# A change to a kernel

A Trainium2 kernel in raw Bass. Each change is traced through the code before it is run; then its result is given, and at the end why.

## The inputs

From the reference program:

~~~python
kernel_name = 'mk_decoder_preln_d1_seqx_r8_5bb291'
~~~

The reference program's inputs, by name, type and shape:

~~~text
x: float32 [8, 256, 128]
ctx_1024: float32 [8, 256, 128]
L0_attn_norm_w: float32 [128]
L0_attn_Wq: float32 [128, 1024]
L0_attn_Wkv: float32 [128, 2048]
L0_attn_Wout: float32 [1024, 128]
L0_attn_Wg: float32 [128, 16]
L0_ffn_Wg: float32 [128, 12]
L0_ffn_Wup: float32 [12, 128, 512]
L0_ffn_bup: float32 [12, 512]
L0_ffn_Wdown: float32 [12, 512, 128]
L0_ffn_bdown: float32 [12, 128]
~~~

## The kernel

This version passes the check below. Parts that the changes do not touch are left out, as marked.

~~~python
from contextlib import ExitStack
import numpy as np
import concourse.bass as bass
from concourse import mybir
F32 = mybir.dt.float32
F32R = mybir.dt.float32r
BF16 = mybir.dt.bfloat16
I32 = mybir.dt.int32
ALU = mybir.AluOpType
ACT = mybir.ActivationFunctionType
AX = mybir.AxisListType
P = 128
B, S, D = 8, 256, 128
T = S // P
NT = B * T
H, DH = 16, 64
PAIRS = H // 2
BLOCKS = 3
RH, RD = 16, 8
HALF = RH * RD * RD // 2
E, HID, TOPK = 12, 512, 3
HC = HID // P
N = B * S
SLOTS = 256
HALVES = SLOTS // P
UNITS = (N * TOPK + E * (P - 1)) // P
EARLY = -(-((B - 2) * S * TOPK - E * (SLOTS - 1)) // SLOTS)
SMALL = E - 1
LATE = -(-(UNITS - HALVES * EARLY - SMALL) // HALVES)
BIG = EARLY + LATE
TILES = BIG + SMALL
DEPTH = 6
CAP = N + SLOTS
PAD = S + SLOTS
ROWS = E * CAP + SLOTS
ROW = D + 2
SKIP = 1 << 20
FOUT = 4
SCALE = DH ** -0.5
NEG = -3.0e38
FOUND = 3.0e38
LN_EPS = 1e-5
RMS_EPS = float(np.finfo(np.float32).eps)
MAGIC = float(0x5F3759DF)
MAX8 = 8
LGW = E + MAX8
def retention_tables():
    half = RD // 2
    base = (np.arange(0, RD, 2, dtype=np.float32) + np.float32(0.4 * RD)) / np.float32(1.4 * RD)
# ... lines 50 to 55 left out
    sign = np.tile([-1.0, 1.0], half)
# ... lines 57 to 61 left out
    return np.stack(out).reshape(4, T, P, D).transpose(2, 0, 1, 3).astype(np.float32).copy()
def bc(ap, dim, n):
    shape = list(ap.shape)
    return ap.unsqueeze(dim).broadcast_to(shape[:dim] + [n] + shape[dim:])
def decoder(nc, x, ctx, norm_w, wq, wkv, wout, wg, f_wg, f_wup, f_bup, f_wdown, f_bdown, tables, out):
    with ExitStack() as stack:
        def sb(name, shape, dt=F32):
            return stack.enter_context(nc.sbuf_tensor(name, shape, dt))
        def bank(name):
            return stack.enter_context(nc.psum_tensor(name, [P, 512], F32))
        def sem(name):
            return stack.enter_context(nc.semaphore(name))
        x_all = sb("x_all", [P, NT, D])
        wq_sb = sb("wq_sb", [P, H * DH])
        wkv_sb = sb("wkv_sb", [P, 2 * H * DH])
# ... lines 77 to 109 left out
        p_sb = sb("p_sb", [P, 2, 2, BLOCKS * P])
        pT = sb("pT", [P, 2, 2, (BLOCKS + 1) * P])
# ... lines 112 to 116 left out
        x2b = sb("x2b", [P, T, D])
# ... lines 118 to 125 left out
        ctx_b = sb("ctx_b", [P, T, D])
# ... lines 127 to 157 left out
        result_row = sb("result_row", [P, T, TOPK], I32)
        packed = sb("packed", [P, T, TOPK, ROW])
        padding = sb("padding", [P, PAD // P, ROW])
# ... lines 161 to 182 left out
        base = sb("base", [P, E + 1])
# ... lines 184 to 190 left out
        row_i = sb("row_i", [P, DEPTH, HALVES], I32)
        weight = sb("weight", [P, DEPTH, HALVES])
        bdn_sb = sb("bdn_sb", [P, E, D])
        with ExitStack() as first:
            def early(name, shape):
                return first.enter_context(nc.sbuf_tensor(name, shape, F32R))
            kv_hi, kv_lo = early("kv_hi", [P, T, 2, HALF]), early("kv_lo", [P, T, 2, HALF])
            wv_hi, wv_lo = early("wv_hi", [P, H * DH]), early("wv_lo", [P, H * DH])
            wqk_hi, wqk_lo = early("wqk_hi", [P, 2, H * DH]), early("wqk_lo", [P, 2, H * DH])
        hT = sb("hT", [P, 2, HC, SLOTS])
        y_in = sb("y_in", [P, TOPK * FOUT * D])
        y_sb = sb("y_sb", [P, DEPTH, HALVES, D])
        wup_hi = sb("wup_hi", [P, 2, HID], F32R)
        wup_lo = sb("wup_lo", [P, 2, HID], F32R)
        xgT_hi = sb("xgT_hi", [P, 2, SLOTS], F32R)
        xgT_lo = sb("xgT_lo", [P, 2, SLOTS], F32R)
        xg = sb("xg", [P, DEPTH, HALVES, ROW])
        sb("rest_of_early", [P, 512])
        y3 = [a[:, 0:TOPK * FOUT * D].rearrange("p (k n d) -> p k n d", k=TOPK, n=FOUT) for a in (
            wkv_sb, y_in,
            p_sb[:, :, :, :].rearrange("p a h k -> p (a h k)"), pT[:, :, :, :].rearrange("p a h k -> p (a h k)"))]
        kv_last = wkv_sb[:, :].rearrange("p (t a n) -> p t a n", t=T, a=2)
        spare = sb("spare", [P, 1])
        spare_p = sb("spare_p", [P, 3 + T * TOPK])
        sc = stack.enter_context(nc.psum_tensor("sc", [P, 3, 512], F32))
        zb = bank("zb")
        tb = [bank("tb_a"), bank("tb_b")]
# ... lines 218 to 221 left out
        def halves(n):
            return HALVES if n < BIG else 1
        def results_before(n):
            return 16 * sum(halves(m) for m in range(n % DEPTH, n, DEPTH))
        def wup_one(n):
            return v_sb[:, n % 2, 0:HID // DH, :].rearrange("p h d -> p (h d)")
        def xgT_one(n):
            return v_sb[:, n % 2, HID // DH:HID // DH + P // DH, :].rearrange("p h d -> p (h d)")
        def place_of(n):
            if n < EARLY:
                return first_plan, n
            return (plan, n - EARLY) if n < BIG else (small_plan, n - BIG)
        def state_bank(b, half):
            return ob if b == B - 1 and half else xb
        def ffn_out(n):
            return ob if n > 1 and n % 2 == 0 else zb
        FIRST, OTHERS = slice(0, P), slice(P, H * DH)
        LAST_CHAIN = 3
        def score_bank(w, h):
            return 1 if h else 2 * w
        def score_place(w, h):
            return score_bank(w, h) - w
        ld_x, ld_xs, ld_wq, ld_wk, ld_wv, ld_wo, ld_n, ld_g, ld_tab, ld_bd, ld_ctx, ld_up, ld_dn, stored = (
            sem(n) for n in ("ld_x", "ld_xs", "ld_wq", "ld_wk", "ld_wv", "ld_wo", "ld_n", "ld_g", "ld_tab", "ld_bd", "ld_ctx", "ld_up", "ld_dn", "stored"))
        ld_e = [sem(f"ld_e{u}") for u in range(DEPTH)]
        scattered = [sem(f"scattered{u}") for u in range(DEPTH)]
        dispatched, padded, ld_y = sem("dispatched"), sem("padded"), [sem(f"ld_y{c}") for c in range(NT // FOUT)]
        consts = sem("consts")
        consts_v = sem("consts_v")
        tables_ready = sem("tables_ready")
        pe_bup, a_bup, a_wqk = sem("pe_bup"), sem("a_bup"), sem("a_wqk")
        stat1 = sem("stat1")
        pe_S, pe_T, pe_PV, pe_Z, pe_XT, pe_G, pe_V, pe_OUT, pe_RET, pe_XN, pe_LG = (
            sem(n) for n in ("pe_S", "pe_T", "pe_PV", "pe_Z", "pe_XT", "pe_G", "pe_V", "pe_OUT",
                             "pe_RET", "pe_XN", "pe_LG"))
        v_nm, v_split, v_xlo, v_rg, v_norm, v_V, v_x1, v_x2, v_xn2, v_ret, v_xc3, v_xn3, v_lg, v_dl, v_xrn, v_chain = (
            sem(n) for n in ("v_nm", "v_split", "v_xlo", "v_rg", "v_norm", "v_V", "v_x1", "v_x2", "v_xn2", "v_ret", "v_xc3", "v_xn3",
                             "v_lg", "v_dl", "v_xrn", "v_chain"))
        a_P, a_PA, a_qk, a_hi_wv, a_PT, a_V, a_xT, a_xN, a_ge, a_xn3T, a_el = (
            sem(n) for n in ("a_P", "a_PA", "a_qk", "a_hi_wv", "a_PT", "a_V", "a_xT", "a_xN", "a_ge", "a_xn3T", "a_el"))
        a_kv, v_kv = sem("a_kv"), sem("v_kv")
        p_kv, p_q, p_sum, p_ret, p_pack, p_keep, p_cell, p_chain = (
            sem(n) for n in ("p_kv", "p_q", "p_sum", "p_ret", "p_pack", "p_keep", "p_cell", "p_chain"))
        pe_CNT, v_hit, v_filled, v_slot, v_pad, v_first, v_plan, v_fin = (sem(n) for n in ("pe_CNT", "v_hit", "v_filled", "v_slot", "v_pad", "v_first", "v_plan", "v_fin"))
        f_row = sem("f_row")
        f_T, f_hi, f_w, f_xg, f_up, f_gelu, f_dn, f_y, f_out = (
            sem(n) for n in ("f_T", "f_hi", "f_w", "f_xg", "f_up", "f_gelu", "f_dn", "f_y", "f_out"))
        xs = nc.dram_tensor("tokens_by_expert", (ROWS, ROW), F32, kind="Internal").ap()
        ys = nc.dram_tensor("results_by_token", (TOPK * N, D), F32, kind="Internal").ap()
        def at(b, per, k):
            if isinstance(b, tuple):
                return b[0] * per + (b[1] * per + k)
            return b * per + k
        def wait(eng, s, value):
            if not isinstance(value, int) or value > 0:
                eng.wait_ge(s, value)
        def back(b):
            return (b[0], b[1] - 1) if isinstance(b, tuple) else b - 1
        def after(b):
            return (b[0], b[1] + 1) if isinstance(b, tuple) else b + 1
        def tile_of(b, t):
            return (b[0] * T + (b[1] * T + t)) if isinstance(b, tuple) else b * T + t
        def lagged(cur, prev, s, lag):
            b = cur if s >= lag else prev
            if b is None:
                return None
            return b, (s - lag) % PAIRS
        block = stack.enter_context(nc.Block())
        @block.sync
        def _(sp):
            x_v = x.rearrange("b (t p) d -> p (b t) d", p=P)
            sp.dma_start(x_all[:, 0:T, :], x_v[:, 0:T, :]).then_inc(ld_x, 16)
            sp.dma_start(wkv_sb[:, 0:H * DH], wkv[:, 0:H * DH]).then_inc(ld_wk, 16)
            sp.dma_start(wkv_sb[:, H * DH:], wkv[:, H * DH:]).then_inc(ld_wv, 16)
            sp.dma_start(x_all[:, T:NT, :], x_v[:, T:NT, :]).then_inc(ld_xs, 16)
            sp.dma_start(tab[:, :, :, :], tables).then_inc(ld_tab, 16)
            sp.dma_start(ctx_b[:, :, :], ctx[0].rearrange("(t p) d -> p t d", p=P)).then_inc(ld_ctx, 16)
            sp.dma_start(wout_sb[:, :, :], wout.rearrange("(c p) d -> p c d", p=P)).then_inc(ld_wo, 16)
            sp.dma_start(fwg_sb[:, :], f_wg).then_inc(ld_wo, 16)
            sp.dma_start(bup_rows[:, :], f_bup.rearrange("e (c p) -> (e c) p", p=P)).then_inc(ld_wo, 16)
            sp.dma_start(bdn_sb[:, :, :], f_bdown.rearrange("(a e) d -> a e d", a=1).broadcast_to([P, E, D])).then_inc(ld_bd, 16)
            sp.dma_start(wup_all[:, :, :], f_wup.rearrange("e d n -> d e n")).then_inc(ld_up, 16)
            for e in range(E):
                sp.dma_start(wdn_all[:, e, :, :], f_wdown[e].rearrange("(c p) d -> p c d", p=P)).then_inc(ld_dn, 16)
            ctx_v = ctx.rearrange("b (t p) d -> b p t d", p=P)
            with sp.Fori(0, B - 1) as i:
                sp.wait_ge(p_kv, at((i, 1), T, 0))
                sp.dma_start(ctx_b[:, :, :], ctx_v[bass.ds(i + 1, 1)].rearrange("a p t d -> p (a t) d")).then_inc(ld_ctx, 16)
            def load(n):
                u = n % DEPTH
                table, k = place_of(n)
                if n >= DEPTH:
                    sp.wait_ge(f_row, n - DEPTH + 1)
                if n - DEPTH >= BIG:
                    sp.wait_ge(f_T, n - DEPTH + 1)
                r = sp.value_load(table[0:1, 0, k:k + 1], min_val=0, max_val=E * CAP)
                if n == 0:
                    sp.wait_ge(pe_Z, B * PAIRS)
                    sp.wait_ge(dispatched, (1 + (B - 2) * T * TOPK) * 16)
                if n == EARLY:
                    sp.wait_ge(dispatched, (1 + B * T * TOPK) * 16)
                sp.dma_start(xg[:, u, 0:halves(n), :], xs[bass.ds(r, halves(n) * P), :].rearrange("(a p) w -> p a w", p=P)).then_inc(ld_e[u], 16)
            sp.wait_ge(v_first, 1)
            for n in range(DEPTH):
                load(n)
            sp.wait_ge(v_pad, 1)
            with sp.Fori(0, E) as i:
                r = sp.value_load(pad_row[0:1, bass.ds(i, 1)], min_val=0, max_val=E * CAP - PAD)
                sp.dma_start(xs[bass.ds(r, PAD), :].rearrange("(a p) w -> p a w", p=P), padding[:, :, :]).then_inc(padded, 16)
            for n in range(DEPTH, EARLY):
                load(n)
            sp.wait_ge(v_plan, 1)
            for n in range(EARLY, TILES):
                if n == BIG - 1:
                    sp.wait_ge(v_plan, 2)
                load(n)
            sp.wait_ge(v_plan, 3)
            reached = [sp.value_load(landed[0:1, u:u + 1], min_val=results_before(BIG + (u - BIG) % DEPTH),
                                     max_val=results_before(TILES + (u - TILES) % DEPTH)) for u in range(DEPTH)]
            for u in range(DEPTH):
                sp.wait_ge(scattered[u], reached[u])
            y_v = ys.rearrange("(k n p) d -> p k n d", k=TOPK, p=P)
            for c in range(NT // FOUT):
                for k in range(TOPK):
                    n = slice(c * FOUT, (c + 1) * FOUT)
                    sp.dma_start(y3[c][:, k, :, :], y_v[:, k, n, :]).then_inc(ld_y[c], 16)
            out_v = out.rearrange("b (t p) d -> p (b t) d", p=P)
            for c in range(NT // FOUT):
                n = slice(c * FOUT, (c + 1) * FOUT)
                sp.wait_ge(f_out, c + 1)
                sp.dma_start(out_v[:, n, :], x_all[:, n, :]).then_inc(stored, 16)
            sp.wait_ge(stored, 16 * (NT // FOUT))
            for u in range(DEPTH):
                sp.wait_ge(scattered[u], results_before(TILES + (u - TILES) % DEPTH))
        @block.gpsimd
        def _(pool):
            pool.memset(ident[:, :], 0.0).then_inc(p_chain, 1)
            pool.wait_ge(p_chain, 1)
            pool.affine_select(out=ident[:, :], in_=ident[:, :], compare_op=ALU.not_equal, fill=1.0, base=0,
                               pattern=[[-1, P]], channel_multiplier=1).then_inc(consts, 1)
            pool.memset(ident16[:, :], 0.0).then_inc(p_chain, 1)
            pool.memset(mask16[:, :, :], 0.0).then_inc(p_chain, 1)
            pool.memset(tri[:, :], 1.0).then_inc(p_chain, 1)
            pool.memset(tri16[:, :], 1.0).then_inc(p_chain, 1)
            pool.memset(upto[:, :, :], 1.0).then_inc(p_chain, 1)
            pool.wait_ge(p_chain, 6)
            pool.affine_select(out=ident16[:, :], in_=ident16[:, :], compare_op=ALU.not_equal, fill=1.0, base=0,
                               pattern=[[-1, P]], channel_multiplier=1).then_inc(consts, 1)
            pool.affine_select(out=mask16[:, :, :], in_=mask16[:, :, :], compare_op=ALU.is_ge, fill=NEG, base=0,
                               pattern=[[0, 2], [-1, P]], channel_multiplier=1).then_inc(consts, 1)
            for m in (tri, tri16):
                pool.affine_select(out=m[:, :], in_=m[:, :], compare_op=ALU.is_ge, fill=0.0, base=0,
                                   pattern=[[1, P]], channel_multiplier=-1).then_inc(consts, 1)
            exact = dict(allow_small_or_imprecise_dtypes=True)
            pool.iota(region[:, :], [[CAP, E]], base=0, channel_multiplier=0, **exact).then_inc(tables_ready, 1)
            pool.iota(steps256[:, :], [[SLOTS, N // SLOTS]], base=0, channel_multiplier=0, **exact).then_inc(tables_ready, 1)
            pool.iota(steps128[:, :], [[P, N // P]], base=0, channel_multiplier=0, **exact).then_inc(tables_ready, 1)
            pool.iota(tau[:, :], [[1, LATE]], base=0, channel_multiplier=0, **exact).then_inc(tables_ready, 1)
            pool.iota(result_row[:, :, :], [[P, T], [N, TOPK]], base=0, channel_multiplier=1).then_inc(tables_ready, 1)
            pool.memset(padding[:, :, 0:D], 0.0)
            pool.memset(padding[:, :, D + 1:ROW], 0.0).then_inc(tables_ready, 1)
            pool.iota(padding[:, :, D:D + 1].bitcast(I32), [[0, PAD // P], [0, 1]], base=SKIP, channel_multiplier=0).then_inc(tables_ready, 1)
            pool.affine_select(out=upto[:, :, :], in_=upto[:, :, :], compare_op=ALU.is_ge, fill=0.0, base=0,
                               pattern=[[1, E], [-1, E]], channel_multiplier=0).then_inc(tables_ready, 1)
            pool.wait_ge(tables_ready, 7)
            pool.dma_start(xs[E * CAP:ROWS, :].rearrange("(a p) w -> p a w", p=P), padding[:, 0:SLOTS // P, :]).then_inc(dispatched, 16)
            pool.memset(spare_p[:, :], 0.0).then_inc(p_cell, 1)
            pool.wait_ge(ld_tab, 16)
            pool.wait_ge(v_split, 5)
            LINKS = 3 + 1 + 3
            BASE = 6
            def rotate(b, link0, src, dst, which):
                c, s = tab[:, 2 * which], tab[:, 2 * which + 1]
                def pairs(a):
                    return a.rearrange("p t (n two) -> p t n two", two=2)
                pool.tensor_tensor(kq1[:, :, :], src[:, :, :], c, ALU.mult).then_inc(p_chain, 1)
                for a, o in ((0, 1), (1, 0)):
                    pool.tensor_tensor(pairs(kq2[:, :, :])[:, :, :, a], pairs(src[:, :, :])[:, :, :, o],
                                       pairs(s)[:, :, :, a], ALU.mult).then_inc(p_chain, 1)
                pool.wait_ge(p_chain, at(b, LINKS, BASE + link0 + 3))
                return pool.tensor_tensor(dst[:, :, :], kq1[:, :, :], kq2[:, :, :], ALU.add)
            def keys(b, at_b, link0):
                pool.wait_ge(ld_ctx, at(b, 16, 16))
                rotate(at_b, link0, ctx_b, kt, 1).then_inc(p_chain, 1)
            def outer(b):
                wait(pool, pe_RET, at(b, 4, 0))
                keys(b, b, 0)
                pool.wait_ge(p_chain, at(b, LINKS, BASE + 4))
                for t in range(T):
                    products(t, kv).then_inc(p_kv, 1)
            def products(t, into):
                k = kt[:, t, :].rearrange("p (h d) -> p h d", h=RH)
                v = ctx_b[:, t, :].rearrange("p (h e) -> p h e", h=RH)
                o = into[:, t, :, :].rearrange("p a (h d e) -> p (a h) d e", d=RD, e=RD)
                return pool.tensor_tensor(o, bc(k, 3, RD), bc(v, 2, RD), ALU.mult)
            def retained(b, t):
                for half in range(2):
                    pool.wait_ge(v_ret, at(b, 4, 2 * t + half + 1))
                    n = 2 * (2 * t + half)
                    q4, q2 = sum4[:, :, :], sum2[:, :, :]
                    pr = prod[:, half, :].rearrange("p (n d) -> p n d", d=RD)
                    pool.tensor_tensor(q4, pr[:, :, 0:4], pr[:, :, 4:8], ALU.add).then_inc(p_sum, 1)
                    pool.wait_ge(p_sum, at(b, 8, n + 1))
                    pool.tensor_tensor(q2, q4[:, :, 0:2], q4[:, :, 2:4], ALU.add).then_inc(p_sum, 1)
                    pool.wait_ge(p_sum, at(b, 8, n + 2))
                    pool.tensor_tensor(ret[:, t, half * 64:(half + 1) * 64], q2[:, :, 0], q2[:, :, 1], ALU.add).then_inc(p_ret, 1)
            def queries(b, link0=4):
                if b == B - 2:
                    pool.wait_ge(p_chain, at(b, LINKS, BASE + link0))
                pool.wait_ge(v_xn2, at(b, 1, 1))
                rotate(b, link0, xn2, qt, 0).then_inc(p_q, 1)
            def carry(n):
                return pool.tensor_tensor(spare_p[:, n:n + 1], tri[:, 0:1], tri[:, 0:1], ALU.mult)
            def pack(b):
                pool.wait_ge(v_xn3, at(b, 1, 1))
                wait(pool, dispatched, at(b, 16 * T * TOPK, 16))
                carry(0)
                for t in range(T):
                    ins = pool.tensor_copy(packed[:, t, :, 0:D], bc(xn3[:, t, :], 1, TOPK))
                ins.then_inc(p_pack, 1)
            def send(b, n):
                t, k = divmod(n, TOPK)
                pool.indirect_dma_start(
                    out=xs, out_offset=bass.IndirectOffsetOnAxis(ap=slot_i[:, t, k:k + 1], axis=0),
                    in_=packed[:, t, k, :], in_offset=None).then_inc(dispatched, 16)
            def begin(b):
                if b == B - 1:
                    pool.wait_ge(padded, E * 16)
                pool.wait_ge(v_slot, at(b, 1, 1))
                pool.wait_ge(p_pack, at(b, 1, 1))
                carry(1)
            def dispatch(b):
                begin(b)
                for n in range(T * TOPK):
                    send(b, n)
            def keep(b):
                pool.wait_ge(v_x2, at(b, 1, 1))
                carry(2)
                pool.tensor_copy(x_all[:, bass.ds(tile_of(b, 0), T), :], x2b[:, :, :]).then_inc(p_keep, 1)
            def first_half(b, cur):
                begin(b)
                send(b, 0)
                pool.wait_ge(v_norm, at(cur, PAIRS, 1))
                carry(4)
                send(b, 1)
                pool.wait_ge(v_nm, at(cur, PAIRS, 4))
                carry(5)
                send(b, 2)
            def batch(b, older):
                queries(b)
                if older is not None:
                    send(older, 3)
                for t in range(T):
                    retained(b, t)
                    if older is not None:
                        send(older, 4 + t)
                keep(b)
                pack(b)
                outer(after(b))
                first_half(b, after(after(b)))
            outer(0)
            batch(0, None)
            with pool.Fori(0, B - 3) as i:
# ... lines 485 to 487 left out
            send(B - 3, 3)
            retained(B - 2, 0)
            send(B - 3, 4)
            retained(B - 2, 1)
            send(B - 3, 5)
            products(0, kv_last).then_inc(p_kv, 1)
            keep(B - 2)
            products(1, kv_last).then_inc(p_kv, 1)
            pack(B - 2)
            def scatter(n):
                u = n % DEPTH
                pool.wait_ge(p_cell, n + 1)
                pool.wait_ge(f_y, n + 1)
                carry(3).then_inc(p_cell, 1)
                for a in range(halves(n)):
                    pool.indirect_dma_start(
                        out=ys, out_offset=bass.IndirectOffsetOnAxis(ap=row_i[:, u, a:a + 1], axis=0),
                        in_=y_sb[:, u, a, :], in_offset=None,
                        bounds_check=TOPK * N - 1, oob_is_err=False).then_inc(scattered[u], 16)
            begin(B - 2)
            for n in range(3):
                send(B - 2, n)
            queries(B - 1)
            send(B - 2, 3)
            retained(B - 1, 0)
            scatter(0)
            send(B - 2, 4)
            keep(B - 1)
            send(B - 2, 5)
            scatter(1)
            pack(B - 1)
            dispatch(B - 1)
            for n in range(2, TILES):
                scatter(n)
        @block.scalar
        def _(act):
# ... lines 524 to 526 left out
            def high_q(c):
                act.activation(wqk_hi[:, 0, c], wq_sb[:, c], ACT.Copy, scale=SCALE).then_inc(a_wqk, 1)
            def high_k(c):
                act.activation(wqk_hi[:, 1, c], wkv_sb[:, c], ACT.Copy).then_inc(a_wqk, 1)
            def xT_out(b):
                act.wait_ge(pe_XT, at(b, 1, 1))
                act.activation(xN[:, :], zb[:, S:2 * S], ACT.Copy, scale=normw_sb[:, 0:1])
                act.activation(xN_hi[:, :], zb[:, S:2 * S], ACT.Copy, scale=normw_sb[:, 0:1]).then_inc(a_xN, 1)
            def next_x(b):
                act.wait_ge(v_xlo, at(b, 1, 1))
                if b != 0:
                    act.wait_ge(pe_Z, at(back(b), PAIRS, PAIRS))
                act.activation(xT_hi[:, :], xN_hi[:, :], ACT.Copy)
                act.activation(xT_lo[:, :], xN_lo[:, :], ACT.Copy).then_inc(a_xT, 1)
            def qk_out(b, s):
                act.wait_ge(pe_Z, at(b, PAIRS, s + 1))
                act.activation(qk[:, :, :].rearrange("p h j -> p (h j)"), zb[:, :], ACT.Copy).then_inc(a_qk, 1)
            def probs(b, s):
                act.wait_ge(v_nm, at(b, PAIRS, s + 1))
                w = s % 2
                for h in (1, 0):
                    k, n = score_bank(w, h), score_place(w, h)
                    act.activation(p_sb[:, w, h, 0:P], sc[:, k, S:S + P], ACT.Exp, bias=nmx[:, w, 0, n:n + 1],
                                   accum_out=total[:, w, 0, h:h + 1])
                    act.activation(p_sb[:, w, h, P:3 * P], sc[:, k, 0:S], ACT.Exp, bias=nmx[:, w, 1, n:n + 1],
                                   accum_out=total[:, w, 1, h:h + 1]).then_inc(a_PA if h else a_P, 1)
            def pT_out(b, s):
                act.wait_ge(pe_T, at(b, PAIRS, s + 1))
                wait(act, v_norm, at(b, PAIRS, s - 1))
                for h in range(2):
                    ins = act.activation(pT[:, s % 2, h, :], tb[h][:, :], ACT.Copy)
                ins.then_inc(a_PT, 1)
            def v_out(b, n, src, t, half):
                act.wait_ge(pe_V, at(b, 4, n))
                act.activation(v_sb[:, t, half * 8:half * 8 + 8, 0:DH], src[:, :].rearrange("p (h d) -> p h d", h=8), ACT.Copy).then_inc(a_V, 1)
            def kv_high(b, t):
                act.wait_ge(p_kv, at(b, T, t + 1))
                act.activation(kv_hi[:, t, :, :], kv[:, t, :, :], ACT.Copy).then_inc(a_kv, 1)
# ... lines 565 to 623 left out
            def gelu(n):
                for j in range(2):
                    act.wait_ge(f_up, 2 * n + j + 1)
                    w = halves(n) * P
                    for m in range(2):
                        c = 2 * j + m
                        ins = act.activation(hT[:, n % 2, c, 0:w], ffn_up[n % 2][j][:, m * w:(m + 1) * w],
                                             ACT.Gelu, bias=bup_sb[:, bass.ds(expert[n], 1), c:c + 1].rearrange("p a c -> p (a c)"))
                    ins.then_inc(f_gelu, 1)
# ... lines 633 to 644 left out
            def tokens_high(n):
                act.wait_ge(f_T, n + 1)
                to = xgT_hi[:, n % 2, :] if n < BIG else xgT_one(n)
                act.activation(to, ffn_T[:, 0:halves(n) * P], ACT.Copy).then_inc(f_hi, 1)
            def tile(n):
                if n + 1 < TILES:
                    up_high(n + 1)
                    tokens_high(n + 1)
                gelu(n)
# ... lines 654 to 667 left out
            def x_T(b):
                pe.wait_ge(v_xrn, at(b, 1, 1))
                for t in range(T):
                    ins = pe.transpose(zb[:, S + t * P:S + (t + 1) * P], xrn[:, t, :], ident[:, :])
                ins.then_inc(pe_XT, 1)
            def split_product(o, lhs, rhs, last):
                for n, (l, m) in enumerate(((0, 0), (0, 1), (1, 0))):
                    ins = pe.matmul(o, lhs[l], rhs[m], start=(n == 0), stop=(last and n == 2), skip_group_check=True)
                return ins
# ... lines 677 to 737 left out
            def expert_biases():
                pe.wait_ge(ld_wo, 48)
                pe.wait_ge(a_V, 1)
                pe.transpose(xb[:, 0:E * HC], bup_rows[:, :], ident[0:E * HC, 0:E * HC]).then_inc(pe_bup, 1)
            def gates(b, older):
                if older is not None:
                    pe.wait_ge(v_lg, at(older, 1, 1))
                else:
                    pe.wait_ge(ld_g, 16)
                for t in range(T):
                    ins = pe.matmul(xb[:, 32 + t * H:32 + (t + 1) * H], xN[:, t * P:(t + 1) * P], wg_sb[:, :], start=True, stop=True)
                ins.then_inc(pe_G, 1)
# ... lines 750 to 798 left out
            def ffn_in(b):
                pe.wait_ge(v_xc3, at(b, 1, 1))
                pe.wait_ge(v_ret, at(b, 4, 4))
                for t in range(T):
                    ins = pe.transpose(xb[:, t * P:(t + 1) * P], xc3[:, t, :], ident[:, :])
                ins.then_inc(pe_XN, 1)
            def logits(b):
                pe.wait_ge(a_xn3T, at(b, 1, 1))
                for t in range(T):
                    ins = pe.matmul(xb[:, t * E:(t + 1) * E], xn3T[:, t * P:(t + 1) * P], fwg_sb[:, :], start=True, stop=True)
                ins.then_inc(pe_LG, 1)
            def counts(cur, b):
                pe.wait_ge(v_hit, at(b, 1, 1))
                if cur is not None:
                    pe.wait_ge(a_ge, at(cur, 1, 1))
                o = [xb[:, 64 + n * E:64 + (n + 1) * E] for n in range(3)]
                pe.matmul(o[0], tri16[:, :], hit16[:, 0, :], start=True, stop=True)
                pe.matmul(o[1], ones16[:, :], hit16[:, 0, :], start=True, stop=False)
                pe.matmul(o[1], tri16[:, :], hit16[:, 1, :], start=False, stop=True)
                pe.matmul(o[2], ones16[:, :], hit16[:, 0, :], start=True, stop=False)
                pe.matmul(o[2], ones16[:, :], hit16[:, 1, :], start=False, stop=True).then_inc(pe_CNT, 1)
# ... lines 820 to 854 left out
            def batch(cur, prev, nxt):
                for s in range(1, PAIRS):
                    step(cur, prev, nxt, None, s)
                step(nxt, cur, None, prev, 0)
# ... lines 859 to 944 left out
        def _(dve):
# ... lines 946 to 952 left out
            def rsqrt(link, out_, val, n):
                y, a, t = nwy[:, 0:n], nwa[:, 0:n], nwt[:, 0:n]
                link(dve.tensor_single_scalar(t.bitcast(I32), val.bitcast(I32), 1, ALU.logical_shift_right))
                link(dve.tensor_scalar(y.bitcast(I32), t.bitcast(I32), -1.0, MAGIC, ALU.mult, ALU.add))
                for k in range(3):
                    link(dve.scalar_tensor_tensor(a, y, -0.5, y, ALU.mult, ALU.mult))
                    link(dve.scalar_tensor_tensor(t, a, 1.0, val, ALU.mult, ALU.mult))
                    link(dve.scalar_tensor_tensor(y if k < 2 else out_, t, 1.5, y, ALU.add, ALU.mult))
            n1 = [0]
            def link1(ins):
                n1[0] += 1
                ins.then_inc(stat1, 1)
                dve.wait_ge(stat1, n1[0])
            def first_stats(a, z):
                for n in range(a, z):
                    ins = dve.bn_stats(st6[:, n, :], x_all[:, n, :])
                return ins
            def first_moments(a, z):
                for n in range(a, z):
                    ins = dve.bn_aggr(mv[:, n, :], st6[:, n, :])
                return ins
            def first_scale(a, z):
                link1(dve.tensor_scalar(ms[:, a:z], mv[:, a:z, 1], 1.0 + RMS_EPS, LN_EPS * RMS_EPS, ALU.mult, ALU.add))
                rsqrt(link1, rs1[:, a:z], ms[:, a:z], z - a)
# ... lines 977 to 980 left out
            CHAIN = 50
            sent = [0]
            def chain(i=None):
                def link(ins, carry=False):
                    sent[0] += 1
                    ins.then_inc(v_chain, 1)
                    dve.wait_ge(v_chain, sent[0] if i is None else i * CHAIN + sent[0])
                    if carry:
                        dve.memset(spare[:, :], 0.0)
                return link
            def norm_in(b):
                wait(dve, pe_XT, at(b, 1, 0))
                for t in range(T):
                    n = tile_of(b, t)
                    ins = dve.tensor_scalar(xrn[:, t, :], x_all[:, bass.ds(n, 1), :].rearrange("p a d -> p (a d)"),
                                            mv[:, bass.ds(n, 1), 0], rs1[:, bass.ds(n, 1)], ALU.subtract, ALU.mult)
                ins.then_inc(v_xrn, 1)
            def maxima(b, s):
                dve.wait_ge(pe_S, at(b, PAIRS, s + 1))
                w = s % 2
                dve.tensor_reduce(nmx[:, w, 0, :], sc[:, w:w + 2, S:S + P], AX.X, ALU.max, negate=True)
                dve.tensor_reduce(nmx[:, w, 1, :], sc[:, w:w + 2, 0:S], AX.X, ALU.max, negate=True).then_inc(v_nm, 1)
            def x_low(b):
                dve.wait_ge(a_xN, at(b, 1, 1))
                dve.tensor_tensor(xN_lo[:, :], xN[:, :], xN_hi[:, :], ALU.subtract).then_inc(v_xlo, 1)
            def ratio(b, s, link):
                if s == 0:
                    dve.wait_ge(a_ge, at(b, 1, 1))
                    link(dve.tensor_scalar(gate1[:, :, :], gexp[:, :, :], 1.0, None, ALU.add))
                    link(dve.reciprocal(gate[:, :, :], gate1[:, :, :]))
                dve.wait_ge(a_P, at(b, PAIRS, s + 1))
                link(dve.reciprocal(rr[:, :, :], total[:, s % 2, :, :]))
                dve.tensor_tensor(rg[:, s % 2, :, :].rearrange("p t (h d) -> p t h d", h=2), bc(rr[:, :, :], 3, DH),
                                  bc(gate[:, :, 2 * s:2 * s + 2], 3, DH), ALU.mult).then_inc(v_rg, 1)
            def scale_out(b, s):
                dve.wait_ge(pe_PV, at(b, PAIRS, s + 1))
                dve.tensor_tensor(oT[:, s, :, :], ob[:, 0:S].rearrange("p (t i) -> p t i", t=T),
                                  pT[:, s % 2, :, BLOCKS * P:], ALU.mult).then_inc(v_norm, 1)
            def v_out(b, n, src, t, half):
                dve.wait_ge(pe_V, at(b, 4, n))
                dve.tensor_copy(v_sb[:, t, half * 8:half * 8 + 8, 0:DH], src[:, :].rearrange("p (h d) -> p h d", h=8)).then_inc(v_V, 1)
# ... lines 1022 to 1031 left out
            def deviation(link, dst):
                link(dve.tensor_scalar(dst[:, :], bmv[:, :, 1], LN_EPS, None, ALU.add))
                rsqrt(link, dst[:, :], dst[:, :], T)
            def first_residual(b, link):
                dve.wait_ge(pe_OUT, at(b, 1, 1))
                ins = dve.tensor_tensor(x1b[:, :, :], x_all[:, bass.ds(tile_of(b, 0), T), :],
                                        xb[:, 0:S].rearrange("p (t d) -> p t d", t=T), ALU.add)
                ins.then_inc(v_x1, 1)
                dve.wait_ge(v_x1, at(b, 1, 1))
                centre(link, x1b, xn2).then_inc(v_xn2, 1)
            def kv_low(b, t):
                dve.wait_ge(a_kv, at(b, T, t + 1))
                dve.tensor_tensor(kv_lo[:, t, :, :], kv[:, t, :, :], kv_hi[:, t, :, :], ALU.subtract).then_inc(v_kv, 1)
            def read_state(b, t, half):
                n = 2 * t + half
                dve.wait_ge(pe_RET, at(b, 4, n + 1))
                if n == 0:
                    dve.wait_ge(p_q, at(b, 1, 1))
                if n >= 2:
                    dve.wait_ge(p_ret, at(b, 4, n - 1))
                q = qt[:, t, half * 64:(half + 1) * 64].rearrange("p (h d) -> p h d", h=8)
                dve.tensor_tensor(prod[:, half, :].rearrange("p (h e d) -> p h e d", h=8, e=RD),
                                  state_bank(b, half)[:, :].rearrange("p (h d e) -> p h e d", h=8, d=RD),
                                  bc(q, 2, RD), ALU.mult).then_inc(v_ret, 1)
            def add_state(t, half, link):
                link(dve.tensor_reduce(ret[:, t, half * 64:(half + 1) * 64], prod[:, half, :].rearrange("p (n d) -> p n d", d=RD), AX.X, ALU.add))
            def second_residual(b, link):
                dve.wait_ge(p_ret, at(b, 4, 4 if b != B - 1 else 2))
                for t in range(T):
                    ins = dve.scalar_tensor_tensor(x2b[:, t, :], ret[:, t, :], brs[:, t:t + 1], x1b[:, t, :], ALU.mult, ALU.add)
                ins.then_inc(v_x2, 1)
                dve.wait_ge(v_x2, at(b, 1, 1))
                centre(link, x2b, xc3).then_inc(v_xc3, 1)
            def scale_third():
                for t in range(T):
                    ins = dve.tensor_scalar(xn3[:, t, :], xc3[:, t, :], brs3[:, t:t + 1], None, ALU.mult)
                ins.then_inc(v_xn3, 1)
            def route_a(b, link):
                dve.wait_ge(pe_LG, at(b, 1, 1))
                dve.tensor_tensor(lg[:, :, 0:E], xb[:, 0:T * E].rearrange("p (t e) -> p t e", t=T),
                                  bc(brs3[:, :], 2, E), ALU.mult).then_inc(v_lg, 1)
                dve.wait_ge(consts_v, 3)
                dve.wait_ge(v_lg, at(b, 1, 1))
                for t in range(T):
                    ins = dve.max(top[:, t, :], lg[:, t, :])
                link(ins)
                dve.tensor_tensor(dl[:, :, :], lg[:, :, 0:E], bc(top[:, :, 0], 2, E), ALU.subtract).then_inc(v_dl, 1)
            def choose(link):
                link(dve.tensor_copy(pick[:, :, 0:TOPK], top[:, :, 0:TOPK]), carry=True)
                for t in range(T):
                    ins = dve.match_replace(rep[:, t, :], pick[:, t, :], lg[:, t, :], FOUND)
                link(ins)
                dve.tensor_single_scalar(hit16[:, :, :], rep[:, :, 0:E], FOUND, ALU.is_equal).then_inc(v_hit, 1)
                link(dve.tensor_single_scalar(hit[:, :, :], rep[:, :, 0:E], FOUND, ALU.is_equal))
# ... lines 1086 to 1153 left out
            def batch(cur, prev, nxt, link):
                for s in range(2, PAIRS):
                    step(cur, prev, nxt, None, s, link)
                    if s == 2 and nxt is not None:
                        norm_in(nxt)
                for s in range(2):
                    step(nxt, cur, None, prev, s, link)
            def low_q(c):
                dve.scalar_tensor_tensor(wqk_lo[:, 0, c], wq_sb[:, c], SCALE, wqk_hi[:, 0, c], ALU.mult, ALU.subtract).then_inc(v_split, 1)
            def low_k(c):
                dve.tensor_tensor(wqk_lo[:, 1, c], wkv_sb[:, c], wqk_hi[:, 1, c], ALU.subtract).then_inc(v_split, 1)
# ... lines 1165 to 1190 left out
            M = N // SLOTS
            def tile_ends(link, todo):
                link(dve.tensor_tensor(uptot[:, :, :], upto[:, :, :], bc(todo, 1, E), ALU.mult))
                link(dve.tensor_reduce(ends[:, :], uptot[:, :, :], AX.X, ALU.add))
# ... lines 1195 to 1217 left out
            def late_plan(link):
                link(dve.scalar_tensor_tensor(count[:, :], filled[:, :], float(-P), region[:, :], ALU.add, ALU.subtract))
                link(dve.tensor_tensor(more[:, :, :], bc(count[:, :], 2, M), bc(steps256[:, :], 1, E), ALU.is_gt))
                link(dve.tensor_reduce(whole[:, :], more[:, :, :], AX.X, ALU.add))
                link(dve.tensor_tensor(tiles_of[:, :], whole[:, :], used[:, :], ALU.subtract))
                tile_ends(link, tiles_of[:, :])
                tile_rows(link, whole[:, :], LATE, plan, SLOTS).then_inc(v_plan, 1)
            def small_units(link):
                link(dve.tensor_tensor(count[:, :], filled[:, :], region[:, :], ALU.subtract))
                link(dve.tensor_tensor(more128[:, :, :], bc(count[:, :], 2, N // P), bc(steps128[:, :], 1, E), ALU.is_gt))
                link(dve.tensor_reduce(units[:, :], more128[:, :, :], AX.X, ALU.add))
                link(dve.tensor_tensor(ahead[:, :], tiles_of[:, :], ends[:, :], ALU.subtract))
                link(dve.tensor_scalar(ahead[:, :], ahead[:, :], float(LATE), 0.0, ALU.add, ALU.max))
                link(dve.tensor_tensor(ahead[:, :], ahead[:, :], tiles_of[:, :], ALU.min))
                link(dve.tensor_tensor(used[:, :], used[:, :], ahead[:, :], ALU.add))
                link(dve.scalar_tensor_tensor(tiles_of[:, :], used[:, :], float(-HALVES), units[:, :], ALU.mult, ALU.add))
            def small_rows(link):
                tile_ends(link, tiles_of[:, :])
                link(tile_rows(link, units[:, :], E, small_plan, P))
                dve.tensor_tensor(plan[:, 0, LATE - 1:LATE], plan[:, 0, LATE - 1:LATE], small_plan[:, 0, SMALL:E], ALU.min).then_inc(v_plan, 1)
            def tiles_held(link):
                link(dve.tensor_scalar(real[:, :], tau[:, 0:E], ends[:, E - 1:E], None, ALU.is_lt))
                link(dve.memset(real[:, SMALL:E], 0.0))
                link(dve.tensor_reduce(held[:, :], real[:, :].rearrange("p (g u) -> p u g", u=DEPTH), AX.X, ALU.add))
                for u in range(DEPTH):
                    j = (u - BIG) % DEPTH
                    ins = dve.tensor_scalar(landed[:, u:u + 1], held[:, j:j + 1], 16.0, float(results_before(BIG + j)), ALU.mult, ALU.add)
                ins.then_inc(v_plan, 1)
# ... lines 1246 to 1272 left out
            def results(n):
                u = n % DEPTH
                if n == 0:
                    dve.wait_ge(ld_bd, 16)
                dve.wait_ge(f_dn, n + 1)
                h = halves(n)
                link(dve.tensor_tensor(y_sb[:, u, 0:h, :], ffn_out(n)[:, 0:h * D].rearrange("p (a d) -> p a d", a=h),
                                  bdn_sb[:, bass.ds(expert[n], 1), :].broadcast_to([P, h, D]), ALU.add))
                for a in range(h):
                    ins = dve.tensor_scalar(y_sb[:, u, a, :], y_sb[:, u, a, :], weight[:, u, a:a + 1], None, ALU.mult)
                ins.then_inc(f_y, 1)
# ... lines 1284 to 1322 left out
                    small_units(link)
                if n == EARLY + 1:
                    small_rows(link)
                if n == EARLY + 2:
                    tiles_held(link)
            results(TILES - 1)
            fin = [0]
            def linkp(ins):
                fin[0] += 1
                ins.then_inc(v_fin, 1)
                dve.wait_ge(v_fin, fin[0])
            dve.wait_ge(p_keep, B)
            for c in range(NT // FOUT):
                dve.wait_ge(ld_y[c], 16 * TOPK)
                n = slice(c * FOUT, (c + 1) * FOUT)
                for k in range(TOPK):
                    ins = dve.tensor_tensor(x_all[:, n, :], x_all[:, n, :], y3[c][:, k, :, :], ALU.add)
                    if k < TOPK - 1:
                        linkp(ins)
                ins.then_inc(f_out, 1)
_INS = ['x', 'ctx_1024', 'L0_attn_norm_w', 'L0_attn_Wq', 'L0_attn_Wkv', 'L0_attn_Wout', 'L0_attn_Wg', 'L0_ffn_Wg',
        'L0_ffn_Wup', 'L0_ffn_bup', 'L0_ffn_Wdown', 'L0_ffn_bdown']
def kernel(**inputs):
    import concourse.bacc as bacc
    from concourse.bass_utils import run_bass_kernel_spmd
    nc = bacc.Bacc("TRN2", target_bir_lowering=False, num_devices=1)
    arrays, args = {}, []
    for name in _INS:
        arrays[f"in_{name}"] = np.ascontiguousarray(inputs[name])
    arrays["in_tables"] = retention_tables()
    for name, a in arrays.items():
        args.append(nc.dram_tensor(name, a.shape, mybir.dt.from_np(a.dtype), kind="ExternalInput").ap())
    args.append(nc.dram_tensor("out_0", (B, S, D), F32, kind="ExternalOutput").ap())
    decoder(nc, *args)
    r = run_bass_kernel_spmd(nc, [arrays], core_ids=[0])
    return r.results[0]["out_0"]
~~~

## The check

Each version is built for the chip and then run in the instruction-level simulator with its race detector on. The run must end, and the outputs must be finite and agree with the reference within bounds. A version can fail by a data race, a semaphore race, a deadlock, NaN or inf, wrong values, a read of memory that it has not written, or a refusal by the build. The simulator fills memory that was never written with NaN and refuses most reads of bytes that still belong to an earlier tile.

## Change 1, to the kernel above

~~~diff
--- before.py
+++ after.py
@@ -34,7 +34,6 @@
 PAD = S + SLOTS
 ROWS = E * CAP + SLOTS
 ROW = D + 2
-SKIP = 1 << 20
 FOUT = 4
 SCALE = DH ** -0.5
 NEG = -3.0e38
@@ -198,7 +197,6 @@
             wv_hi, wv_lo = early("wv_hi", [P, H * DH]), early("wv_lo", [P, H * DH])
             wqk_hi, wqk_lo = early("wqk_hi", [P, 2, H * DH]), early("wqk_lo", [P, 2, H * DH])
         hT = sb("hT", [P, 2, HC, SLOTS])
-        y_in = sb("y_in", [P, TOPK * FOUT * D])
         y_sb = sb("y_sb", [P, DEPTH, HALVES, D])
         wup_hi = sb("wup_hi", [P, 2, HID], F32R)
         wup_lo = sb("wup_lo", [P, 2, HID], F32R)
@@ -206,9 +204,7 @@
         xgT_lo = sb("xgT_lo", [P, 2, SLOTS], F32R)
         xg = sb("xg", [P, DEPTH, HALVES, ROW])
         sb("rest_of_early", [P, 512])
-        y3 = [a[:, 0:TOPK * FOUT * D].rearrange("p (k n d) -> p k n d", k=TOPK, n=FOUT) for a in (
-            wkv_sb, y_in,
-            p_sb[:, :, :, :].rearrange("p a h k -> p (a h k)"), pT[:, :, :, :].rearrange("p a h k -> p (a h k)"))]
+        odd_sums = wkv_sb[:, :].rearrange("p (n d) -> p n d", n=NT)
         kv_last = wkv_sb[:, :].rearrange("p (t a n) -> p t a n", t=T, a=2)
         spare = sb("spare", [P, 1])
         spare_p = sb("spare_p", [P, 3 + T * TOPK])
@@ -245,7 +241,7 @@
             sem(n) for n in ("ld_x", "ld_xs", "ld_wq", "ld_wk", "ld_wv", "ld_wo", "ld_n", "ld_g", "ld_tab", "ld_bd", "ld_ctx", "ld_up", "ld_dn", "stored"))
         ld_e = [sem(f"ld_e{u}") for u in range(DEPTH)]
         scattered = [sem(f"scattered{u}") for u in range(DEPTH)]
-        dispatched, padded, ld_y = sem("dispatched"), sem("padded"), [sem(f"ld_y{c}") for c in range(NT // FOUT)]
+        dispatched, padded, cleared, kept, ld_y = sem("dispatched"), sem("padded"), sem("cleared"), sem("kept"), [sem(f"ld_y{c}") for c in range(NT // FOUT)]
         consts = sem("consts")
         consts_v = sem("consts_v")
         tables_ready = sem("tables_ready")
@@ -260,14 +256,14 @@
         a_P, a_PA, a_qk, a_hi_wv, a_PT, a_V, a_xT, a_xN, a_ge, a_xn3T, a_el = (
             sem(n) for n in ("a_P", "a_PA", "a_qk", "a_hi_wv", "a_PT", "a_V", "a_xT", "a_xN", "a_ge", "a_xn3T", "a_el"))
         a_kv, v_kv = sem("a_kv"), sem("v_kv")
-        p_kv, p_q, p_sum, p_ret, p_pack, p_keep, p_cell, p_chain = (
-            sem(n) for n in ("p_kv", "p_q", "p_sum", "p_ret", "p_pack", "p_keep", "p_cell", "p_chain"))
+        p_kv, p_q, p_sum, p_ret, p_pack, p_cell, p_chain = (
+            sem(n) for n in ("p_kv", "p_q", "p_sum", "p_ret", "p_pack", "p_cell", "p_chain"))
         pe_CNT, v_hit, v_filled, v_slot, v_pad, v_first, v_plan, v_fin = (sem(n) for n in ("pe_CNT", "v_hit", "v_filled", "v_slot", "v_pad", "v_first", "v_plan", "v_fin"))
         f_row = sem("f_row")
         f_T, f_hi, f_w, f_xg, f_up, f_gelu, f_dn, f_y, f_out = (
             sem(n) for n in ("f_T", "f_hi", "f_w", "f_xg", "f_up", "f_gelu", "f_dn", "f_y", "f_out"))
         xs = nc.dram_tensor("tokens_by_expert", (ROWS, ROW), F32, kind="Internal").ap()
-        ys = nc.dram_tensor("results_by_token", (TOPK * N, D), F32, kind="Internal").ap()
+        ys = [nc.dram_tensor(f"sums_of_{name}_tiles", (N + PAD, D), F32, kind="Internal").ap() for name in ("even", "odd")]
         def at(b, per, k):
             if isinstance(b, tuple):
                 return b[0] * per + (b[1] * per + k)
@@ -304,9 +300,19 @@
             for e in range(E):
                 sp.dma_start(wdn_all[:, e, :, :], f_wdown[e].rearrange("(c p) d -> p c d", p=P)).then_inc(ld_dn, 16)
             ctx_v = ctx.rearrange("b (t p) d -> b p t d", p=P)
-            with sp.Fori(0, B - 1) as i:
-                sp.wait_ge(p_kv, at((i, 1), T, 0))
-                sp.dma_start(ctx_b[:, :, :], ctx_v[bass.ds(i + 1, 1)].rearrange("a p t d -> p (a t) d")).then_inc(ld_ctx, 16)
+            kept_v = ys[0][0:N, :].rearrange("(b t p) d -> b p t d", t=T, p=P)
+            def keep(b):
+                sp.wait_ge(v_x2, at(b, 1, 1))
+                to = kept_v[b] if isinstance(b, int) else kept_v[bass.ds(b[0], 1)].rearrange("a p t d -> p (a t) d")
+                sp.dma_start(to, x2b[:, :, :]).then_inc(kept, 16)
+            sp.wait_ge(tables_ready, 8)
+            sp.dma_start(ys[1].rearrange("(n p) d -> p n d", p=P), bc(padding[:, 0, 0:D], 1, (N + PAD) // P)).then_inc(cleared, 16)
+            sp.wait_ge(p_kv, T)
+            sp.dma_start(ctx_b[:, :, :], ctx_v[1]).then_inc(ld_ctx, 16)
+            with sp.Fori(0, B - 2) as i:
+                sp.wait_ge(p_kv, at((i, 2), T, 0))
+                sp.dma_start(ctx_b[:, :, :], ctx_v[bass.ds(i + 2, 1)].rearrange("a p t d -> p (a t) d")).then_inc(ld_ctx, 16)
+                keep((i, 0))
             def load(n):
                 u = n % DEPTH
                 table, k = place_of(n)
@@ -324,12 +330,14 @@
             sp.wait_ge(v_first, 1)
             for n in range(DEPTH):
                 load(n)
+            keep(B - 2)
             sp.wait_ge(v_pad, 1)
             with sp.Fori(0, E) as i:
                 r = sp.value_load(pad_row[0:1, bass.ds(i, 1)], min_val=0, max_val=E * CAP - PAD)
                 sp.dma_start(xs[bass.ds(r, PAD), :].rearrange("(a p) w -> p a w", p=P), padding[:, :, :]).then_inc(padded, 16)
             for n in range(DEPTH, EARLY):
                 load(n)
+            keep(B - 1)
             sp.wait_ge(v_plan, 1)
             for n in range(EARLY, TILES):
                 if n == BIG - 1:
@@ -340,11 +348,10 @@
                                      max_val=results_before(TILES + (u - TILES) % DEPTH)) for u in range(DEPTH)]
             for u in range(DEPTH):
                 sp.wait_ge(scattered[u], reached[u])
-            y_v = ys.rearrange("(k n p) d -> p k n d", k=TOPK, p=P)
             for c in range(NT // FOUT):
-                for k in range(TOPK):
-                    n = slice(c * FOUT, (c + 1) * FOUT)
-                    sp.dma_start(y3[c][:, k, :, :], y_v[:, k, n, :]).then_inc(ld_y[c], 16)
+                n = slice(c * FOUT, (c + 1) * FOUT)
+                for sums, to in zip(ys, (x_all, odd_sums)):
+                    sp.dma_start(to[:, n, :], sums[0:N, :].rearrange("(n p) d -> p n d", p=P)[:, n, :]).then_inc(ld_y[c], 16)
             out_v = out.rearrange("b (t p) d -> p (b t) d", p=P)
             for c in range(NT // FOUT):
                 n = slice(c * FOUT, (c + 1) * FOUT)
@@ -377,10 +384,10 @@
             pool.iota(steps256[:, :], [[SLOTS, N // SLOTS]], base=0, channel_multiplier=0, **exact).then_inc(tables_ready, 1)
             pool.iota(steps128[:, :], [[P, N // P]], base=0, channel_multiplier=0, **exact).then_inc(tables_ready, 1)
             pool.iota(tau[:, :], [[1, LATE]], base=0, channel_multiplier=0, **exact).then_inc(tables_ready, 1)
-            pool.iota(result_row[:, :, :], [[P, T], [N, TOPK]], base=0, channel_multiplier=1).then_inc(tables_ready, 1)
+            pool.iota(result_row[:, :, :], [[P, T], [0, TOPK]], base=0, channel_multiplier=1).then_inc(tables_ready, 1)
             pool.memset(padding[:, :, 0:D], 0.0)
             pool.memset(padding[:, :, D + 1:ROW], 0.0).then_inc(tables_ready, 1)
-            pool.iota(padding[:, :, D:D + 1].bitcast(I32), [[0, PAD // P], [0, 1]], base=SKIP, channel_multiplier=0).then_inc(tables_ready, 1)
+            pool.iota(padding[:, :, D:D + 1].bitcast(I32), [[P, PAD // P], [0, 1]], base=N, channel_multiplier=1).then_inc(tables_ready, 1)
             pool.affine_select(out=upto[:, :, :], in_=upto[:, :, :], compare_op=ALU.is_ge, fill=0.0, base=0,
                                pattern=[[1, E], [-1, E]], channel_multiplier=0).then_inc(tables_ready, 1)
             pool.wait_ge(tables_ready, 7)
@@ -454,10 +461,6 @@
                 begin(b)
                 for n in range(T * TOPK):
                     send(b, n)
-            def keep(b):
-                pool.wait_ge(v_x2, at(b, 1, 1))
-                carry(2)
-                pool.tensor_copy(x_all[:, bass.ds(tile_of(b, 0), T), :], x2b[:, :, :]).then_inc(p_keep, 1)
             def first_half(b, cur):
                 begin(b)
                 send(b, 0)
@@ -475,7 +478,6 @@
                     retained(b, t)
                     if older is not None:
                         send(older, 4 + t)
-                keep(b)
                 pack(b)
                 outer(after(b))
                 first_half(b, after(after(b)))
@@ -491,19 +493,24 @@
             retained(B - 2, 1)
             send(B - 3, 5)
             products(0, kv_last).then_inc(p_kv, 1)
-            keep(B - 2)
             products(1, kv_last).then_inc(p_kv, 1)
             pack(B - 2)
             def scatter(n):
                 u = n % DEPTH
                 pool.wait_ge(p_cell, n + 1)
+                if n == 0:
+                    pool.wait_ge(cleared, 16)
+                    pool.wait_ge(kept, 16 * (B - 2))
+                if n == EARLY:
+                    pool.wait_ge(kept, 16 * B)
+                if n > 1:
+                    pool.wait_ge(scattered[(n - 2) % DEPTH], results_before(n - 2 + DEPTH))
                 pool.wait_ge(f_y, n + 1)
                 carry(3).then_inc(p_cell, 1)
                 for a in range(halves(n)):
                     pool.indirect_dma_start(
-                        out=ys, out_offset=bass.IndirectOffsetOnAxis(ap=row_i[:, u, a:a + 1], axis=0),
-                        in_=y_sb[:, u, a, :], in_offset=None,
-                        bounds_check=TOPK * N - 1, oob_is_err=False).then_inc(scattered[u], 16)
+                        out=ys[n % 2], out_offset=bass.IndirectOffsetOnAxis(ap=row_i[:, u, a:a + 1], axis=0),
+                        in_=y_sb[:, u, a, :], in_offset=None, compute_op=ALU.add).then_inc(scattered[u], 16)
             begin(B - 2)
             for n in range(3):
                 send(B - 2, n)
@@ -512,7 +519,6 @@
             retained(B - 1, 0)
             scatter(0)
             send(B - 2, 4)
-            keep(B - 1)
             send(B - 2, 5)
             scatter(1)
             pack(B - 1)
@@ -1057,6 +1063,7 @@
                 link(dve.tensor_reduce(ret[:, t, half * 64:(half + 1) * 64], prod[:, half, :].rearrange("p (n d) -> p n d", d=RD), AX.X, ALU.add))
             def second_residual(b, link):
                 dve.wait_ge(p_ret, at(b, 4, 4 if b != B - 1 else 2))
+                wait(dve, kept, at(b, 16, 0))
                 for t in range(T):
                     ins = dve.scalar_tensor_tensor(x2b[:, t, :], ret[:, t, :], brs[:, t:t + 1], x1b[:, t, :], ALU.mult, ALU.add)
                 ins.then_inc(v_x2, 1)
@@ -1326,20 +1333,10 @@
                 if n == EARLY + 2:
                     tiles_held(link)
             results(TILES - 1)
-            fin = [0]
-            def linkp(ins):
-                fin[0] += 1
-                ins.then_inc(v_fin, 1)
-                dve.wait_ge(v_fin, fin[0])
-            dve.wait_ge(p_keep, B)
             for c in range(NT // FOUT):
-                dve.wait_ge(ld_y[c], 16 * TOPK)
+                dve.wait_ge(ld_y[c], 16 * 2)
                 n = slice(c * FOUT, (c + 1) * FOUT)
-                for k in range(TOPK):
-                    ins = dve.tensor_tensor(x_all[:, n, :], x_all[:, n, :], y3[c][:, k, :, :], ALU.add)
-                    if k < TOPK - 1:
-                        linkp(ins)
-                ins.then_inc(f_out, 1)
+                dve.tensor_tensor(x_all[:, n, :], x_all[:, n, :], odd_sums[:, n, :], ALU.add).then_inc(f_out, 1)
 _INS = ['x', 'ctx_1024', 'L0_attn_norm_w', 'L0_attn_Wq', 'L0_attn_Wkv', 'L0_attn_Wout', 'L0_attn_Wg', 'L0_ffn_Wg',
         'L0_ffn_Wup', 'L0_ffn_bup', 'L0_ffn_Wdown', 'L0_ffn_bdown']
 def kernel(**inputs):
~~~

### Trace

**Step 1. The diff, in order.**
- `SKIP` goes.
- `y_in` (`[P, 1536]` F32) goes from the group allocated after `first` closes.
- `y3` goes; `odd_sums` views all of `wkv_sb`.
- Semaphores `cleared`, `kept` arrive; `p_keep` goes.
- `ys` becomes two DRAM tensors of N + PAD = 2560 rows.
- SP gains `keep(b)` (x2b to `ys[0]`), a clear of `ys[1]`, and a split ctx loop.
- SP's final loads go to `x_all` and `odd_sums`.
- `result_row` drops the k*N term; padding indices become N + 128a + p.
- Pool's `keep` with `carry(2)` goes; `scatter` accumulates into `ys[n % 2]` under new waits.
- DVE `second_residual` waits on `kept`; the final sum is one add per chunk.

**Step 2. Constants.** EARLY = ceil(1548/256) = 7, UNITS = 59, SMALL = 11, LATE = 17, BIG = 24, TILES = 35. ROW = 130, PAD = 512.

**Step 3. Are accumulates on the same rows ordered?** Tile n waits `scattered[(n-2) % DEPTH]` for `results_before(n - 2 + DEPTH)`. For n = 2 this is slot 0, range(0, 6, 6), value 32. For n = 8 it is slot 0 again, range(0, 12, 6), value 64, covering tiles 0 and 6. For n = 34 it is slot 2, range(2, 38, 6): tiles 2, 8, 14, 20, 26, 32, or 16*(2+2+2+2+1+1) = 160. Tile n+4, the next on that slot, is not issued, so the value means full completion. Tiles of equal parity are ordered; opposite parities use different tensors. The halves of one tile hold different tokens of one expert, and padding indices in any 256-row window of the 512 are distinct. The Trainium skill's DMA page requires unique indices within a DMA and a semaphore wait between accumulates on the same bytes; both hold here.

**Step 4. `kept`.** The loop runs `keep` for 0..5, then 6 and 7 follow, 16 each. DVE waits 16*b before rewriting `x2b`, so `keep(6)` cannot be issued until 96 is complete, and Pool's wait for 96 is unambiguous. Tiles 0..6 hold only tokens of batches 0..5; tile 7 waits 128. The clear waits `tables_ready` 8: five iotas, a memset, an iota, an affine_select. The first padding memset has no increment of its own but precedes the counted one on Pool. `cleared` 16 comes before scatter 0.

**Step 5. Can SP's order deadlock?** Trip i = 0 waits p_kv 4, loads ctx[2], then waits v_x2 1. p_kv 4 comes from `outer(1)`, after `pack(0)`, which already needed v_xn3 1. Trip i = 5 waits p_kv 14 and loads ctx[7]. DVE for batch 7 waits kept 112, from `keep(6)`, behind `wait_ge(v_first, 1)` and six loads needing pe_Z 64 and dispatched 592. Those projections and sends precede batch 7's residual. Where `early_plan` raises v_first is left out, so the printed lines show no cycle.

**Step 6. Rows N.. of `ys[0]`.** `keep` writes rows 0..2047 only, yet even tiles with padding accumulate at rows 2048 and up, reading DRAM never written. The results never reach `sums[0:N]`. Whether the simulator objects is unsettled; it stands as a possible fault of kind E or G.

**Step 7. Final loads.** `x_all` is read by DVE long before, ordered through f_y, the scatters and `reached`. `odd_sums` needs 16*128 = 2048 columns, exactly `wkv_sb`'s 2*1024. Each `ld_y[c]` receives 32, and DVE waits 32. Unused small tiles may still be in flight, but only to rows from N up, outside the read.

**Step 8. Removing `y_in`: what moves?** The addresses after `first` closes reuse its space. Taking stack allocation, bytes per partition for `first`: kv_hi 0..8192, kv_lo ..16384, wv_hi ..20480, wv_lo ..24576, wqk_hi ..32768, wqk_lo 32768..40960.

The later group before the change: hT 8192, y_in 6144, y_sb 6144, wup_hi and wup_lo 8192, xgT_hi and xgT_lo 4096, xg 6*2*130*4 = 6240, rest_of_early 2048. The sum is 41056, which is 96 bytes past 40960. So `spare` and `spare_p` lay just beyond the early region, and `rest_of_early` exists for that.

Now the sum is 41056 - 6144 = 34912. `rest_of_early` keeps its 512 columns, so `spare` starts near 34912 and `spare_p` directly after, both within `wqk_lo` (32768..40960). The offset 34912 - 32768 = 2144 is column 536 of the q half. `spare_p` has 9 columns and lands at about 537 to 552, depending on padding.

**Step 9. Are those bytes live together?** Pool runs `pool.memset(spare_p[:, :], 0.0).then_inc(p_cell, 1)` and only afterwards `pool.wait_ge(v_split, 5)`. DVE's `low_q(c)` writes `wqk_lo[:, 0, c]`, with `OTHERS = slice(P, H * DH)` covering columns 128..1023, and raises `v_split`. No printed wait puts the memset before or after that write. `v_split` only holds back later Pool work.

Later, `carry(0)`, `carry(1)`, `carry(4)` and `carry(5)` write products of `tri` into `spare_p` in every batch, and DVE's `link(..., carry=True)` zeroes `spare` in `choose`. `wqk_lo` is the low part of the q and k weights, made once, and belongs to every batch's projections. The waits of `qk_of` are left out, but `carry(0)` waits only for v_xn3 and dispatched, neither a release of `wqk_lo` by the tensor engine. In `first_half`, `carry(4)` runs when v_norm reports step 0 of a current batch, before that batch's later projections are over. The overview page of the Trainium skill says engines run in parallel and only semaphores order them, so these writes are unordered against live reads and also damage the weights.

**Step 10. Could the placement escape this?** The old total exceeded the early one by only 96 bytes, which fits a deliberate cover. With the cover 6048 bytes short, nothing but the two spare tensors follows in the freed space, and space reuse is the pattern the group already relies on.

**Step 11. Weighing.** The accumulate ordering, `kept`, the final loads and the printed SP order close. The NaN rows of `ys[0]` are possible but met late, at scatters containing padding. The overlap of `spare_p` and `spare` with `wqk_lo` is met in the prologue and again in each batch. It would also give wrong projections, but the race detector should report unordered accesses to the same SBUF bytes first. The forecast is a data race.

Verdict before the run: it fails with a data race (chance of passing: 5 in 100).

### Result

The version failed with a data race.

~~~text
RaceCondition: Single-core race (core 0)
WRITE(wqk_lo) without proper synchronization with prior op WRITE(spare_p) which is Pool instruction #27, but this WRITE is only synchronized with Pool instructions through #25.
Prior Instruction I-782 :  PL Memset out=[dt.float32@spare_p_set:[[9, 128], [1, 9]]] mode=Const constant=0  update:S[p_cell]++1
Current Instruction I-6557 : DVE TensorScalarPtr wait:S[a_wqk]>=3 out=[dt.float32r@wqk_lo_set+128:[[2048, 128], [1, 896]]] in=[dt.float32@wq_sb_set+128:[[1024, 128], [1, 896]], 0.125, dt.float32r@wqk_hi_set+128:[[2048, 128], [1, 896]]] op0=AluOpType.mult reverse0=False op1=AluOpType.subtract reverse1=False apply_transpose=False is_tensor_scalar_addr=False is_scalar_tensor_tensor=True is_tensor_tensor_scan=False negate_second_output=False  update:S[v_split]++1
~~~

## Trying a fix

Steps 8 and 9 found this: the DVE write of wqk_lo from column 128 meets Pool's 9-column memset of spare_p, I-782. rest_of_early must grow by y_in's 1536 columns, restoring every later address. Step 6's unwritten rows N to N + PAD of ys[0] are cleared too.

~~~diff
--- before.py
+++ after.py
@@ -204,5 +204,5 @@
         xgT_lo = sb("xgT_lo", [P, 2, SLOTS], F32R)
         xg = sb("xg", [P, DEPTH, HALVES, ROW])
-        sb("rest_of_early", [P, 512])
+        sb("rest_of_early", [P, 512 + TOPK * FOUT * D])
         odd_sums = wkv_sb[:, :].rearrange("p (n d) -> p n d", n=NT)
         kv_last = wkv_sb[:, :].rearrange("p (t a n) -> p t a n", t=T, a=2)
@@ -308,4 +308,5 @@
             sp.wait_ge(tables_ready, 8)
             sp.dma_start(ys[1].rearrange("(n p) d -> p n d", p=P), bc(padding[:, 0, 0:D], 1, (N + PAD) // P)).then_inc(cleared, 16)
+            sp.dma_start(ys[0][N:N + PAD, :].rearrange("(n p) d -> p n d", p=P), bc(padding[:, 0, 0:D], 1, PAD // P)).then_inc(cleared, 16)
             sp.wait_ge(p_kv, T)
             sp.dma_start(ctx_b[:, :, :], ctx_v[1]).then_inc(ld_ctx, 16)
@@ -500,5 +501,5 @@
                 pool.wait_ge(p_cell, n + 1)
                 if n == 0:
-                    pool.wait_ge(cleared, 16)
+                    pool.wait_ge(cleared, 32)
                     pool.wait_ge(kept, 16 * (B - 2))
                 if n == EARLY:
~~~

With 2048 columns the later group again totals 41056 bytes, past the 40960 of the early one, so both spare tensors leave wqk_lo and the space total equals that of the passing kernel. The second clear writes only rows from N up, apart from keep, and the wait for 32 covers both DMAs. What remains at risk is the accumulating scatter and the left-out lines, which the first fault kept from being tested. Chance of passing: 80 in 100.

The patched version passed the check.

The pass confirms that 2048 columns of cover cure the overlap; a chip run was not made. The freed space becomes cover again, so the saving of `y_in` is given up. The two spare tensors, after `rest_of_early`, are back at their old addresses, while `y_sb` to `xg` stay 6144 bytes lower. The full 1536 columns are not a must, as the try has it: by step 8's sums 6048 bytes, or 1512 columns, reach the end of the early region. No run tested the second clear alone, so its need is unproven; `scatter(0)` now waits for it too.

## Why change 1 failed

The deciding rule, from the message, is that two writes to the same bytes by different engines need synchronization. The Trainium skill's overview likewise says that only semaphores order the engines. In the original kernel `y_in` kept both spare tensors past the early region. A chip would likely be harmed (not run): every `carry` follows `v_split` 5, so its products of `tri` land on low-part weights that are finished if that count includes `low_q(OTHERS)`. The calls that raise `v_split` and the lines of `qk_of` that read the weights are left out.

The trace in hindsight. The forecast was right, by the true cause. Step 8's byte sums recount correctly, and step 9 named the exact pair of the message.

Step 9 is false in one detail: "`carry(4)` and `carry(5)` write products of `tri` into `spare_p` in every batch". They stand only in `first_half`, called from Pool's `batch`; B - 2 and B - 1 use `begin` and `send` without it. Its damage to later projections rests on the left-out `qk_of`, and step 5 leaves `early_plan` open.

The patched version clears step 6's rows of `ys[0]`, so its pass does not settle whether the simulator would have objected to them. It does settle step 5's doubt about deadlock in the simulator.

To carry over. When a change removes a buffer from a group that reuses a closed scope's space, add up both groups in bytes and see which later tensors slide onto early ones still in use. Then look for semaphores that order their accesses, wherever at least one of two accesses on different engines is a write.
